# A change to a kernel

A Trainium2 kernel in Tile for eight cores. Each change is traced through the code before it is run; then its result is given, and at the end why.

## The inputs

From the reference program:

~~~python
kernel_name = 'mk_conv_seq_d1_conv_nchw64_c0af1e'
_drawn_inputs = setup_float32
def setup_float32(seed: int = 0):
    np.random.seed(seed)
    _w = jnp.asarray
    def _rec_inputs():
        import jax
        import jax.numpy as jnp
        _gk = jax.random.key(0)
        x = -0.000125 + 0.9999 * jax.random.normal(jax.random.fold_in(_gk, 1), (2, 64, 512, 512), jnp.float32)
        return x
    x = _rec_inputs()
    def _L0_conv_setup():
        import jax, jax.numpy as jnp
        import numpy as np
        from jax import lax
        _REC_LO = np.array([0.23037781330885523, 0.7148465705525415, 0.6308807679295904, -0.02798376941698385, -0.18703481171888114, 0.030841381835986965, 0.032883011666982945, -0.010597401784997278], dtype=np.float32)
        _DEC_LO = _REC_LO[::-1].copy()
        _DEC_HI = (_REC_LO * np.array([-1.0, 1.0] * 4, dtype=np.float32)).copy()
        _FLEN = 8
        _K = 0.1
        _LN_EPS = 1e-05
        def _dwt_last(x):
            pad = [(0, 0)] * (x.ndim - 1) + [(_FLEN - 1, _FLEN - 1)]
            xe = jnp.pad(x, pad, mode='symmetric')[..., 1:]
            L = xe.shape[-1]
            lhs = xe.reshape(-1, 1, L)
            rhs = jnp.stack([jnp.asarray(_DEC_LO[::-1]), jnp.asarray(_DEC_HI[::-1])])[:, None, :]
            y = lax.conv_general_dilated(lhs, rhs, window_strides=(2,), padding='VALID')
            y = y.reshape(x.shape[:-1] + (2, y.shape[-1]))
            return (y[..., 0, :], y[..., 1, :])
        def _dwt_axis(x, axis):
            x = jnp.swapaxes(x, axis, -1)
            a, d = _dwt_last(x)
            return (jnp.swapaxes(a, axis, -1), jnp.swapaxes(d, axis, -1))
        key = jax.random.key(0)
        k1, k2, k3 = jax.random.split(key, 3)
        B, C, H, W = (2, 64, 512, 512)
        x = jax.random.normal(k1, (B, C, H, W), dtype=jnp.float32)
        conv_w = jax.random.normal(k2, (C, C), dtype=jnp.float32) * (1.0 / np.sqrt(C))
        conv_b = jax.random.normal(k3, (C,), dtype=jnp.float32) * 0.01
        ln_w = jnp.ones((C,), dtype=jnp.float32)
        ln_b = jnp.zeros((C,), dtype=jnp.float32)
        return {'x': x, 'conv_w': conv_w, 'conv_b': conv_b, 'ln_w': ln_w, 'ln_b': ln_b}
    _L0_conv_all = _L0_conv_setup()
    _L0_conv_in = {k: v for k, v in _L0_conv_all.items() if k in ('conv_w', 'conv_b', 'ln_w', 'ln_b', )}
    del _L0_conv_all
    return {
        "x": x,
        "L0_conv_conv_w": _L0_conv_in["conv_w"],
        "L0_conv_conv_b": _L0_conv_in["conv_b"],
        "L0_conv_ln_w": _L0_conv_in["ln_w"],
        "L0_conv_ln_b": _L0_conv_in["ln_b"],
    }
def setup_float32(seed=0):
    import zlib
    import numpy as np
    out = dict(_drawn_inputs(seed))
    spreads = {'L0_conv_ln_w': (1.0, 0.2), 'L0_conv_ln_b': (0.0, 0.1)}
    factors = {'L0_conv_conv_b': 5.937}
    for name, (base, spread) in spreads.items():
        noise = np.random.default_rng([zlib.crc32(name.encode()), seed]).standard_normal(out[name].shape)
        drawn = base * np.exp(spread * noise) if base else spread * noise
        out[name] = jnp.asarray(drawn.astype(out[name].dtype))
    for name, factor in factors.items():
        out[name] = (out[name] * factor).astype(out[name].dtype)
    return out
def setup_inputs():
    return {k: jnp.asarray(v).astype(jnp.bfloat16) for k, v in setup_float32(0).items()}
~~~

## The kernel

This version passes the check below. Lines that stand in the diff are not repeated here, as marked.

~~~python
import numpy as np
import ml_dtypes
from concourse import mybir, bass
from concourse.libnrt import get_dma_mask_from_physical, logical_to_physical_core_id, PhysicalAddress
BF = mybir.dt.bfloat16
F32 = mybir.dt.float32
A = mybir.AluOpType
AF = mybir.ActivationFunctionType
NPBF = ml_dtypes.bfloat16
NU = 9
NR = 2 * NU
SETS = 2
ORD = [1, 4, 2, 6, 5, 3, 7]
NW = 259
REC_LO = np.array([0.23037781330885523, 0.7148465705525415, 0.6308807679295904, -0.02798376941698385,
                   -0.18703481171888114, 0.030841381835986965, 0.032883011666982945, -0.010597401784997278], np.float32)
DEC_HI = REC_LO * np.array([-1.0, 1.0] * 4, np.float32)
FLO = REC_LO
FHI = DEC_HI[::-1].copy()
def input_shard_spec():
    return {}
def _dwt_matrix(filt):
    m = np.zeros((512, NW), np.float32)
    for i in range(NW):
        for t in range(8):
            r = 2 * i - 6 + t
            if r < 0:
                r = -1 - r
            if r > 511:
                r = 1023 - r
            m[r, i] += filt[t]
    return m
def _resize_matrix():
    m = np.zeros((NW, 512), np.float32)
    for h in range(512):
        y = (h + 0.5) * NW / 512 - 0.5
        f = int(np.floor(y))
        t = y - f
        m[min(max(f, 0), NW - 1), h] += 1 - t
        m[min(max(f + 1, 0), NW - 1), h] += t
    return m
GT = [(0, 6), (6, 5), (11, 5)]
PERM = [1, 0] + list(range(2, NU))
COMBO = [(0, 0), (0, 1)] + [(1, j) for j in range(4)] + [(2, j) for j in range(2, 6)] + [(3, j) for j in range(4, 8)] + [(4, 6), (4, 7)]
def _unit_tables(n):
    lo, hi, res = _dwt_matrix(FLO), _dwt_matrix(FHI), _resize_matrix()
    r0 = 16 * (n % 32)
    xs = min(max(r0 - 8, 0), 480)
    hs = int(np.floor((r0 + 0.5) * NW / 512 - 0.5))
    ma = np.zeros((4, 32, 4, 2, 10), np.float32)
    for q in range(10):
        i = hs + q
        if not 0 <= i < NW:
            continue
        for f, m in enumerate((lo, hi)):
            col = m[:, i]
            assert np.abs(col[xs:xs + 32]).sum() >= np.abs(col).sum() * 0.9999
            for cc in range(4):
                ma[cc, :, cc, f, q] = col[xs:xs + 32]
    co = np.zeros((64, 2, 16, 2), np.float32)
    tot = np.zeros(16)
    for ci, (p, j) in enumerate(COMBO):
        for hh in range(2):
            i = hs + 2 * p + hh
            if not 0 <= i < NW:
                continue
            for h in range(2):
                co[:, hh, ci, h] = res[i, r0 + 2 * j + h]
                tot[2 * j + h] += res[i, r0 + 2 * j + h]
    assert np.allclose(tot, 1.0, atol=1e-5)
    return ma.reshape(128, 80), co.reshape(128, 32), (n // 32, xs, r0)
def _tables():
    tma = np.zeros((8, 128, NU, 80), np.float32)
    tco = np.zeros((8, 128, NU, 32), np.float32)
    tof = np.zeros((8, NU * 3), np.int32)
    cache = {}
    for pid in range(8):
        for u in range(NU):
            n = 63 if pid == 0 else (pid - 1) * NU + PERM[u]
            if n not in cache:
                cache[n] = _unit_tables(n)
            ma, co, of = cache[n]
            tma[pid, :, u] = ma
            tco[pid, :, u] = co
            tof[pid, 3 * u:3 * u + 3] = of
    return tma.reshape(8, 128, NU * 80), tco.reshape(8, 128, NU * 32), tof
def _band_w():
    lo, hi = _dwt_matrix(FLO), _dwt_matrix(FHI)
    wb = np.zeros((128, 2, 4, 2, 67), np.float32)
    for k in range(4):
        for w in range(128):
            l = lo[128 * k + w, 64 * k:64 * k + 67]
            g = hi[128 * k + w, 64 * k:64 * k + 67]
            wb[w, 0, k, 0], wb[w, 0, k, 1] = g, -g
            wb[w, 1, k, 0], wb[w, 1, k, 1] = l, l
    return wb
CH = [(0, 128), (128, 128), (256, 3)]
def _band_r():
    res = _resize_matrix()
    rw = np.zeros((128, 3, 512), np.float32)
    rng = []
    for a, (s, n) in enumerate(CH):
        rw[:n, a] = res[s:s + n]
# ... lines 104 to 109 stand in the diff
    x = ins["x"]
    pid = nc.partition_id()
    g = nc.gpsimd
    tma, tco, tof = _tables()
    rw, rng = _band_r()
    d_ma = nc.inline_tensor(tma.astype(NPBF), name="d_ma")
    d_co = nc.inline_tensor(tco.astype(NPBF), name="d_co")
    d_of = nc.inline_tensor(tof, name="d_of")
    d_wb = nc.inline_tensor(_band_w().reshape(128, -1).astype(NPBF), name="d_wb")
    d_rw = nc.inline_tensor(rw.reshape(128, -1).astype(NPBF), name="d_rw")
    selv = np.zeros((2, 64, 8, 8, 2), np.float32)
    for j in range(8):
        for h in range(2):
            selv[h, :, j, j, h] = 1.0 / 64
    d_sv = nc.inline_tensor(selv.reshape(128, 128).astype(NPBF), name="d_sv")
    lo2, hi2 = rng[2]
    NX = hi2 - lo2
    r3 = np.broadcast_to(rw[0:3, 2, lo2:hi2].T[None], (128, NX, 3)).reshape(128, NX * 3)
    d_r3 = nc.inline_tensor(np.ascontiguousarray(r3).astype(NPBF), name="d_r3")
    rsd = nc.dram_tensor("rsd", [NU, 8, 2, 512], BF, kind="Internal")
    cen = np.eye(64, dtype=np.float32) - 1.0 / 64
    d_ce = nc.inline_tensor(np.concatenate([cen, cen], 1).astype(NPBF), name="d_ce")
    arr = [[tc.alloc_semaphore(f"arr{s}_{r}") for r in range(1, 8)] for s in range(SETS)]
    credit = [[tc.alloc_semaphore(f"cr{s}_{r}") for r in range(1, 8)] for s in range(SETS)]
    got = [tc.alloc_semaphore(f"got{s}") for s in range(SETS)]
    NST = 4
    sent = [tc.alloc_semaphore(f"sent{j}") for j in range(NST)]
    from contextlib import ExitStack
    with ExitStack() as es:
        pool = es.enter_context(tc.sbuf_pool(name="sbuf", bufs=1))
        pxw = es.enter_context(tc.sbuf_pool(name="pxw", bufs=4))
        pxm = es.enter_context(tc.sbuf_pool(name="pxm", bufs=4))
        p2 = es.enter_context(tc.sbuf_pool(name="p2", bufs=2))
        p1 = es.enter_context(tc.sbuf_pool(name="p1", bufs=1))
        py = es.enter_context(tc.sbuf_pool(name="py", bufs=4))
        psa = es.enter_context(tc.psum_pool(name="psa", bufs=2))
        psu = es.enter_context(tc.psum_pool(name="psu", bufs=2))
        pse = es.enter_context(tc.psum_pool(name="pse", bufs=1))
        psb = es.enter_context(tc.psum_pool(name="psb", bufs=2))
        psv = es.enter_context(tc.psum_pool(name="psv", bufs=1))
        recv = [[pool.tile([128, 4, 512], BF, name=f"recv{s}_{r}") for r in range(1, 8)] for s in range(SETS)]
        stg = [pool.tile([128, 4, 512], BF, name=f"stg{j}") for j in range(NST)]
        ma = pool.tile([128, NU, 80], BF, name="ma")
        co = pool.tile([128, NU, 32], BF, name="co")
        of = pool.tile([1, NU * 3], mybir.dt.int32, name="of")
        wb = pool.tile([128, 2, 4, 2, 67], BF, name="wb")
        rwt = pool.tile([128, 2, 512], BF, name="rwt")
        sv = pool.tile([128, 8, 16], BF, name="sv")
        rt3 = pool.tile([128, NX, 3], BF, name="rt3")
        lnwh = pool.tile([128, 1], BF, name="lnwh")
        lnw = pool.tile([128, 1], F32, name="lnw")
        ce = pool.tile([64, 128], BF, name="ce")
        w64 = pool.tile([64, 64], BF, name="w64")
        wd1 = pool.tile([64, 64, 2], BF, name="wd1")
        wd2 = pool.tile([64, 2, 64], BF, name="wd2")
        cb = pool.tile([64, 1], BF, name="cb")
        w2 = pool.tile([128, 64], BF, name="w2")
        bd = pool.tile([128, 128], BF, name="bd")
        bc = pool.tile([128, 1], F32, name="bc")
        lnbh = pool.tile([128, 1], BF, name="lnbh")
        lnb = pool.tile([128, 1], F32, name="lnb")
        one = pool.tile([128, 1], F32, name="one")
        epst = pool.tile([128, 1], F32, name="epst")
        def setup_dma():
            q = nc.scalar
            q.dma_start(out=wb[:], in_=d_wb[:, :])
            q.dma_start(out=w64[:], in_=ins["L0_conv_conv_w"][:, :])
            q.dma_start(out=ce[:], in_=d_ce[:, :])
            q.dma_start(out=cb[:], in_=ins["L0_conv_conv_b"].rearrange("(c a) -> c a", a=1))
            q.dma_start(out=co[:], in_=d_co[bass.ds(pid, 1), :, :].rearrange("a p f -> (a p) f"))
            q.dma_start(out=rt3[:], in_=d_r3[:, :])
            q.dma_start(out=rwt[:], in_=d_rw[:, 0:1024])
            q.dma_start(out=sv[:], in_=d_sv[:, :])
            for h in range(2):
                q.dma_start(out=lnbh[64 * h:64 * h + 64], in_=ins["L0_conv_ln_b"].rearrange("(c a) -> c a", a=1))
                q.dma_start(out=lnwh[64 * h:64 * h + 64], in_=ins["L0_conv_ln_w"].rearrange("(c a) -> c a", a=1))
        def setup():
            nc.vector.memset(one[:], 1.0 + 1e-6)
            nc.vector.memset(epst[:], 1e-5)
            nc.vector.memset(bd[:], 0.0)
            for h in range(2):
                nc.vector.tensor_copy(wd1[:, :, h], w64[:])
                nc.vector.tensor_copy(wd2[:, h, :], w64[:])
            pw = psa.tile([128, 512], F32, name="pw", tag="a")
            nc.tensor.matmul(pw[:, 0:64], lhsT=wd1[:], rhs=ce[:, 0:64], start=True, stop=True)
            nc.vector.tensor_copy(w2[:], pw[:, 0:64])
            pw2 = psa.tile([128, 512], F32, name="pw2", tag="a")
            nc.tensor.matmul(pw2[:, 0:64], lhsT=wd2[:], rhs=ce[:, 0:64], start=True, stop=True)
            nc.vector.tensor_copy(bd[0:64, 0:64], pw2[0:64, 0:64])
            nc.vector.tensor_copy(bd[64:128, 64:128], pw2[64:128, 0:64])
            pw3 = psa.tile([128, 512], F32, name="pw3", tag="a")
            nc.tensor.matmul(pw3[:, 0:1], lhsT=ce[:], rhs=cb[:], start=True, stop=True)
            nc.vector.tensor_copy(bc[:], pw3[:, 0:1])
# ... lines 203 to 264 stand in the diff
                            lhs = P[:, k, 5 * f + p]
                            if k > 0 and f == 0:
                                nc.tensor.matmul(puv[:, :, 64 * k:64 * k + 3], lhsT=lhs, rhs=wb[:, f, k, :, 0:3], start=False, stop=False)
                                nc.tensor.matmul(puv[:, :, 64 * k + 3:64 * k + cols], lhsT=lhs, rhs=wb[:, f, k, :, 3:cols], start=False, stop=False)
                            else:
# ... lines 270 to 384 stand in the diff
            v = out.rearrange("b o (j two) w -> b two o j w", two=2)
            for two in range(2):
                nc.sync.dma_start(out=v[b, two, :, h0:h0 + 4, :], in_=t[64 * two:64 * two + 64])
        with tc.If(pid == 0) as cmp:
            def sig(rd, k):
                s = rd % SETS
                g.remote_sem_update_broadcast(credit[s][k], None, replica_group_size=8, release=[recv[s][k][:]])
# ... lines 392 to 417 stand in the diff
                    with tc.tile_critical(done={(got[s], 1): [recv[s][k]]}):
                        nc.sync.clobber_nop([nc.sync.lower_ap(recv[s][k][:])])
                        nc.sync.wait_ge(arr[s][k], 8 * (rd // SETS + 1)).then_inc(got[s], 1)
                    outd(k * NU + PERM[rd // 2], rd % 2, recv[s][k])
                    if i + D < len(seq):
                        sig(*seq[i + D])
        with cmp.Else():
            def off(u, t):
# ... lines 426 to 437 stand in the diff
                        for arm in g.switch_core_id(n=128):
                            me = arm.logical % 8
                            tgt = PhysicalAddress.from_phys(logical_to_physical_core_id(arm.logical - me))
                            if me == 0:
                                g.wait_ge(credit[s][0], 0)
                                continue
                            g.wait_ge(credit[s][me - 1], 2 * (rd // SETS + 1))
# ... lines 445 to 479 stand in the diff
                    g.wait_ge(credit[s][k], 2 * ((NR - s + SETS - 1) // SETS))
~~~

## The check

Each version is built for the chip and then run in the instruction-level simulator with its race detector on. The run must end, and the outputs must be finite and agree with the reference within bounds. A version can fail by a data race, a semaphore race, a deadlock, NaN or inf, wrong values, a read of memory that it has not written, or a refusal by the build. The simulator fills memory that was never written with NaN and refuses most reads of bytes that still belong to an earlier tile. Tile gives a tile its slot at its first write; tiles of one tag take their slots in the order in which the code first writes them, while other ready work may be reordered; a deadlock over slots is found when the kernel is built.

## Change 1, to the kernel above

~~~diff
--- before.py
+++ after.py
@@ -104,6 +104,55 @@
         nz = np.nonzero(np.abs(res[s:s + n]).sum(0))[0]
         rng.append((int(nz[0]), int(nz[-1]) + 1))
     return rw, rng
+PE, ACT, DVE, POOL, SP = "PE", "ACT", "DVE", "POOL", "SP"
+RES = {"xw": 4, "xm": 4, "G": 2, "a": 2, "P": 2, "u": 2, "e": 1, "s": 2, "q": 2, "T": 2, "b": 2, "v": 1,
+       "y": 4, "y2": 4, "R": 1, "st": 4}
+class Op:
+    pass
+class Sched:
+    def __init__(self):
+        self.ops = []
+    def op(self, u, eng, dur, fn, deps=(), lat=0.0, acq=(), rel=()):
+        o = Op()
+        o.u, o.fn, o.deps, o.lat, o.acq, o.rel = u, fn, list(deps), lat, acq, rel
+        o.eng = eng if isinstance(eng, dict) else {eng: dur}
+        o.flex = isinstance(eng, dict)
+        o.idx = len(self.ops)
+        o.done = None
+        self.ops.append(o)
+        return o
+    def emit(self):
+        free = dict.fromkeys((PE, ACT, DVE, POOL, SP), 0.0)
+        res = {k: [0.0] * n for k, n in RES.items()}
+        todo = list(self.ops)
+        order = []
+        while todo:
+            best = {}
+            for o in todo:
+                if o.u > todo[0].u + 4:
+                    break
+                if any(d.done is None for d in o.deps) or any(not res[r] for r in o.acq):
+                    continue
+                t0 = max([d.done + (0.15 if d.by != PE or PE not in o.eng else 0.0) for d in o.deps] + [min(res[r]) + 0.1 for r in o.acq] + [0.0])
+                for e, dur in o.eng.items():
+                    t = max(t0, free[e])
+                    key = (round(t, 2), o.u, o.idx)
+                    if e not in best or key < best[e][0]:
+                        best[e] = (key, o, t, dur)
+            e = min(best, key=lambda e: (best[e][2], best[e][2] + best[e][3]))
+            _, o, t, dur = best[e]
+            for r in o.acq:
+                res[r].remove(min(res[r]))
+            o.by = e
+            free[e] = t + dur
+            o.done = t + dur + o.lat
+            for r in o.rel:
+                res[r].append(o.done)
+            todo.remove(o)
+            order.append((t, len(order), o, e))
+        order.sort(key=lambda v: v[:2])
+        for _, _, o, e in order:
+            o.fn(e) if o.flex else o.fn()
 def kernel(tc, ins, outs):
     nc = tc.nc
     out = outs[0]
@@ -203,62 +252,78 @@
         def setup_late():
             nc.vector.tensor_copy(lnb[:], lnbh[:])
             nc.vector.tensor_copy(lnw[:], lnwh[:])
-        def load_w(b, xs, qs):
-            xw = []
-            for g0, gn in GT:
-                tl = pxw.tile([128, 6, 512], BF, name="xw")
-                src = x.rearrange("b (g cc) h w -> b cc h g w", cc=4)[bass.ds(b, 1), :, bass.ds(xs, 32), g0:g0 + gn, :]
-                for cc in range(4):
-                    qs[cc % len(qs)].dma_start(out=tl[32 * cc:32 * cc + 32, 0:gn], in_=src[0, cc])
-                xw.append(tl)
-            return xw
-        def load_m(b, r0):
-            xm = []
-            for hf in range(2):
-                tl = pxm.tile([128, 4, 512], BF, name="xm")
-                src = x[bass.ds(b, 1), :, bass.ds(r0 + 8 * hf, 8), :].rearrange("b c (j two) w -> b two c j w", two=2)
-                for h in range(2):
-                    nc.sync.dma_start(out=tl[64 * h:64 * h + 64], in_=src[0, h])
-                xm.append(tl)
-            return xm
+        def dma_w(tl, t, b, xs, qs):
+            g0, gn = GT[t]
+            src = x.rearrange("b (g cc) h w -> b cc h g w", cc=4)[bass.ds(b, 1), :, bass.ds(xs, 32), g0:g0 + gn, :]
+            for cc in range(4):
+                qs[cc % len(qs)].dma_start(out=tl[32 * cc:32 * cc + 32, 0:gn], in_=src[0, cc])
+        def dma_m(tl, hf, b, r0):
+            src = x[bass.ds(b, 1), :, bass.ds(r0 + 8 * hf, 8), :].rearrange("b c (j two) w -> b two c j w", two=2)
+            for h in range(2):
+                nc.sync.dma_start(out=tl[64 * h:64 * h + 64], in_=src[0, h])
+        def evac(e, o, i):
+            if e == ACT:
+                nc.scalar.activation(o, i, AF.Copy)
+            else:
+                nc.vector.tensor_copy(o, i)
         def build_g(u):
             G = p2.tile([128, 32, 64], BF, name="G")
             g.tensor_tensor(out=G[:], in0=w2[:, None, :].broadcast_to([128, 32, 64]),
                             in1=co[:, u, :, None].broadcast_to([128, 32, 64]), op=A.mult)
             return G
+        R50 = float(np.sqrt(50.0))
         class Unit:
-            def __init__(self, u, xw, emit):
-                self.u, self.xw, self.emit = u, xw, emit
-            def stage_a(self):
-                u, xw = self.u, self.xw
-                P = p2.tile([128, 4, 10, 64, 2], BF, name="P")
-                self.P = P
-                ei = 0
-                for t, (g0, gn) in enumerate(GT):
-                    for k in range(4):
+            pass
+        def unit_ops(sch, u, emit, load_w1, load_m, first=False):
+            U = Unit()
+            U.xw, U.xm, U.ys, U.y2, U.st = {}, {}, {}, {}, {}
+            op = sch.op
+            ein = {ACT: 0.43, DVE: 0.55}
+            def l_w(t):
+                U.xw[t] = pxw.tile([128, 6, 512], BF, name="xw")
+                load_w1(U.xw[t], t)
+            lw = [op(u, SP, 0.9 if first else 1.85, lambda t=t: l_w(t), lat=2.8, acq=["xw"]) for t in range(3)]
+            def l_m(hf):
+                U.xm[hf] = pxm.tile([128, 4, 512], BF, name="xm")
+                load_m(U.xm[hf], hf)
+            lm = [op(u, SP, 1.25, lambda hf=hf: l_m(hf), lat=3.0, acq=["xm"]) for hf in range(2)]
+            def mk_g():
+                U.G = build_g(u)
+            og = op(u, POOL, 4.5, mk_g, acq=["G"])
+            ae, ams, cms, dms = [], [], [], []
+            for t, (g0, gn) in enumerate(GT):
+                for k in range(4):
+                    h = {}
+                    def a_mm(t=t, k=k, gn=gn, h=h):
+                        if t == 0 and k == 0:
+                            U.P = p2.tile([128, 4, 10, 64, 2], BF, name="P")
                         pa = psa.tile([128, 512], F32, name="pa", tag="a")
+                        h["pa"] = pa
                         for gi in range(gn):
-                            nc.tensor.matmul(pa[:, 80 * gi:80 * gi + 80], lhsT=xw[t][:, gi, 128 * k:128 * k + 128],
+                            nc.tensor.matmul(pa[:, 80 * gi:80 * gi + 80], lhsT=U.xw[t][:, gi, 128 * k:128 * k + 128],
                                              rhs=ma[:, u, :], start=True, stop=True)
-                        o = P[:, k, :, 4 * g0:4 * (g0 + gn), :].rearrange("w f c h -> w c f h")
-                        i = pa[:, 0:80 * gn].rearrange("w (c f h) -> w c f h", f=10, h=2)
-                        if ei % 2 == 0:
-                            nc.scalar.activation(o, i, AF.Copy)
-                        else:
-                            nc.vector.tensor_copy(o, i)
-                        ei += 1
-                        yield
-            def stage_b(self):
-                P = self.P
-                s = p2.tile([128, 5, 256], BF, name="s")
-                sR = p2.tile([128, 5, NX], BF, name="sR")
-                self.s, self.sR = s, sR
-                pe = pse.tile([128, 512], F32, name="pe", tag="e")
-                pev = pe[:, 0:30].rearrange("m (p s w) -> m p s w", p=5, s=2)
-                R50 = float(np.sqrt(50.0))
-                for p in range(5):
-                    pu = psu.tile([128, 512], F32, name="pu", tag="u")
-                    puv = pu[:].rearrange("m (s w) -> m s w", s=2)
+                    m = op(u, PE, 0.055 * gn, a_mm, deps=[lw[t]] + ams[-1:], acq=["a"] + (["P"] if t == 0 and k == 0 else []),
+                           rel=["xw"] if k == 3 else [])
+                    ams.append(m)
+                    def a_ev(e, k=k, g0=g0, gn=gn, h=h):
+                        o = U.P[:, k, :, 4 * g0:4 * (g0 + gn), :].rearrange("w f c h -> w c f h")
+                        i = h["pa"][:, 0:80 * gn].rearrange("w (c f h) -> w c f h", f=10, h=2)
+                        evac(e, o, i)
+                    ae.append(op(u, ein, None, a_ev, deps=[m], rel=["a"]))
+            bms, mult = [], []
+            for p in range(5):
+                n = 256 if p < 4 else 271
+                h = {}
+                def b_mm(p=p, h=h):
+                    P = U.P
+                    if p == 0:
+                        U.s = p2.tile([128, 5, 256], BF, name="s")
+                        U.sR = p2.tile([128, 5, NX], BF, name="sR")
+                        pe = pse.tile([128, 512], F32, name="pe", tag="e")
+                        U.pev = pe[:, 0:30].rearrange("m (p s w) -> m p s w", p=5, s=2)
+                    pt = psu.tile([128, 512], F32, name="pu", tag="u")
+                    puv = pt[:].rearrange("m (s w) -> m s w", s=2)
+                    h["puv"] = puv
                     for k in range(4):
                         cols = 67 if k < 3 else 64
                         for f in range(2):
@@ -270,115 +335,128 @@
                                 nc.tensor.matmul(puv[:, :, 64 * k:64 * k + cols], lhsT=lhs, rhs=wb[:, f, k, :, 0:cols],
                                                  start=(k == 0 and f == 0), stop=(k == 3 and f == 1))
                             if k == 3:
-                                nc.tensor.matmul(pev[:, p], lhsT=lhs, rhs=wb[:, f, k, :, 64:67], start=(f == 0), stop=(f == 1))
-                    n = 256 if p < 4 else 271
-                    sq = p2.tile([128, 2, 272], BF, name="sq")
-                    q = p2.tile([128, 272], BF, name="q")
-                    ln = p2.tile([128, 272], F32, name="ln")
-                    nc.scalar.activation(sq[:, :, 0:256], puv, AF.Square, scale=R50)
+                                nc.tensor.matmul(U.pev[:, p], lhsT=lhs, rhs=wb[:, f, k, :, 64:67], start=(f == 0), stop=(f == 1))
+                bm = op(u, PE, 0.85, b_mm, deps=ae + bms[-1:], acq=["u"] + (["s", "e"] if p == 0 else []), rel=["P"] if p == 4 else [])
+                def b_sq(p=p, h=h):
+                    h["sq"] = p2.tile([128, 2, 272], BF, name="sq")
+                    h["q"] = p2.tile([128, 272], BF, name="q")
+                    h["ln"] = p2.tile([128, 272], F32, name="ln")
+                    nc.scalar.activation(h["sq"][:, :, 0:256], h["puv"], AF.Square, scale=R50)
                     if p == 4:
-                        nc.scalar.activation(sq[:, :, 256:271].rearrange("m s (p w) -> m p s w", w=3), pev, AF.Square, scale=R50)
-                    yield
-                    nc.vector.tensor_tensor(out=q[:, 0:n], in0=sq[:, 0, 0:n], in1=sq[:, 1, 0:n], op=A.add)
-                    yield
-                    nc.scalar.activation(ln[:, 0:n], q[:, 0:n], AF.Ln, bias=one[:])
-                    yield
-                    nc.scalar.activation(q[:, 0:n], ln[:, 0:n], AF.Exp, scale=-1.0)
-                    yield
-                    nc.vector.tensor_tensor(out=s[:, p], in0=puv[:, 0, :], in1=q[:, 0:256], op=A.mult)
-                qe = p1.tile([128, 5, 3], F32, name="qe")
-                me = p1.tile([128, 5, NX, 3], F32, name="me")
-                nc.vector.tensor_tensor(out=qe[:], in0=pev[:, :, 0, :], in1=q[:, 256:271].rearrange("m (p w) -> m p w", w=3), op=A.mult)
-                yield
-                nc.vector.tensor_tensor(out=me[:], in0=qe[:, :, None, :].broadcast_to([128, 5, NX, 3]),
+                        nc.scalar.activation(h["sq"][:, :, 256:271].rearrange("m s (p w) -> m p s w", w=3), U.pev, AF.Square, scale=R50)
+                bms.append(bm)
+                sqo = op(u, ACT, 0.48 if p < 4 else 0.58, b_sq, deps=[bm], acq=["q"])
+                ado = op(u, DVE, 0.2, lambda h=h, n=n: nc.vector.tensor_tensor(
+                    out=h["q"][:, 0:n], in0=h["sq"][:, 0, 0:n], in1=h["sq"][:, 1, 0:n], op=A.add), deps=[sqo])
+                lno = op(u, ACT, 0.4, lambda h=h, n=n: nc.scalar.activation(h["ln"][:, 0:n], h["q"][:, 0:n], AF.Ln, bias=one[:]), deps=[ado])
+                exo = op(u, ACT, 0.31, lambda h=h, n=n: nc.scalar.activation(h["q"][:, 0:n], h["ln"][:, 0:n], AF.Exp, scale=-1.0), deps=[lno])
+                def b_mul(p=p, h=h):
+                    nc.vector.tensor_tensor(out=U.s[:, p], in0=h["puv"][:, 0, :], in1=h["q"][:, 0:256], op=A.mult)
+                    if p == 4:
+                        U.qe = p1.tile([128, 5, 3], F32, name="qe")
+                        nc.vector.tensor_tensor(out=U.qe[:], in0=U.pev[:, :, 0, :],
+                                                in1=h["q"][:, 256:271].rearrange("m (p w) -> m p w", w=3), op=A.mult)
+                mult.append(op(u, DVE, 0.335 if p < 4 else 0.43, b_mul, deps=[exo], rel=["u", "q"] + (["e"] if p == 4 else [])))
+            def x_me():
+                U.me = p1.tile([128, 5, NX, 3], F32, name="me")
+                nc.vector.tensor_tensor(out=U.me[:], in0=U.qe[:, :, None, :].broadcast_to([128, 5, NX, 3]),
                                         in1=rt3[:, None, :, :].broadcast_to([128, 5, NX, 3]), op=A.mult)
-                yield
+            def x_red():
                 with nc.allow_low_precision(reason="bf16 matmul operand"):
-                    nc.vector.tensor_reduce(out=sR[:], in_=me[:], op=A.add, axis=mybir.AxisListType.X)
-            def back(self):
-                u, s, sR, G, xm = self.u, self.s, self.sR, self.G, self.xm
-                T = p2.tile([128, 2, 1024], BF, name="T")
-                for hf in range(2):
-                    for a, (c0, cn) in enumerate(CH[:2]):
+                    nc.vector.tensor_reduce(out=U.sR[:], in_=U.me[:], op=A.add, axis=mybir.AxisListType.X)
+            xme = op(u, DVE, 0.18, x_me, deps=[mult[4]])
+            xre = op(u, DVE, 0.18, x_red, deps=[xme])
+            te = {0: [], 1: []}
+            for hf in range(2):
+                for a in range(2):
+                    h = {}
+                    def c_mm(hf=hf, a=a, h=h):
+                        if hf == 0 and a == 0:
+                            U.T = p2.tile([128, 2, 1024], BF, name="T")
+                        c0, cn = CH[a]
                         pt = psb.tile([128, 512], F32, name="pt", tag="b")
+                        h["pt"] = pt
                         for idx, (p, lo_, ln_, dst) in enumerate(
                                 ((1, 2, 4, 0), (0, 0, 2, 0), (2, 6, 2, 2)) if hf == 0 else ((3, 10, 4, 0), (2, 8, 2, 0), (4, 14, 2, 2))):
-                            nc.tensor.matmul(pt[:, 128 * dst:128 * (dst + ln_)], lhsT=s[:, p, c0:c0 + cn],
-                                             rhs=G[:, 2 * lo_:2 * (lo_ + ln_), :], start=(idx == 0), stop=(idx == 2))
-                        if a == 0:
-                            nc.scalar.activation(T[:, a, 512 * hf:512 * hf + 512], pt[:], AF.Copy)
-                        else:
-                            nc.vector.tensor_copy(T[:, a, 512 * hf:512 * hf + 512], pt[:])
-                        yield
-                pv = psv.tile([128, 512], F32, name="pv", tag="v")
-                self.ys = []
-                pend = []
-                def flush(keep):
-                    while len(pend) > keep:
-                        kind, j, y, y2 = pend.pop(0)
-                        jj = j % 4
-                        if kind == 0:
-                            nc.vector.tensor_tensor(out=y2[:, jj - 1:jj + 1], in0=y[:, jj - 1:jj + 1], in1=y[:, jj - 1:jj + 1], op=A.mult)
-                        else:
-                            nc.tensor.matmul(pv[0:16, :], lhsT=sv[:, j, :], rhs=y2[:, jj, :], start=(j == 0), stop=(j == 7))
-                for hf in range(2):
-                    y = py.tile([128, 4, 512], BF, name="y")
-                    self.ys.append(y)
-                    y2 = p2.tile([128, 4, 512], BF, name="y2")
-                    for jj in range(4):
-                        j = 4 * hf + jj
+                            nc.tensor.matmul(pt[:, 128 * dst:128 * (dst + ln_)], lhsT=U.s[:, p, c0:c0 + cn],
+                                             rhs=U.G[:, 2 * lo_:2 * (lo_ + ln_), :], start=(idx == 0), stop=(idx == 2))
+                    cm = op(u, PE, 0.55, c_mm, deps=mult[0:3] + [og] if hf == 0 else mult[2:5] + [og] + cms[-1:],
+                            acq=["b"] + (["T"] if hf == 0 and a == 0 else []))
+                    cms.append(cm)
+                    def c_ev(e, hf=hf, a=a, h=h):
+                        evac(e, U.T[:, a, 512 * hf:512 * hf + 512], h["pt"][:])
+                    te[hf].append(op(u, {ACT: 0.48, DVE: 0.6}, None, c_ev, deps=[cm], rel=["b"]))
+            vm = []
+            for hf in range(2):
+                yo = []
+                for jj in range(4):
+                    j = 4 * hf + jj
+                    h = {}
+                    def d_mm(j=j, hf=hf, jj=jj, h=h):
+                        if jj == 0:
+                            U.ys[hf] = py.tile([128, 4, 512], BF, name="y")
                         pyt = psb.tile([128, 512], F32, name="pyt", tag="b")
-                        nc.tensor.matmul(pyt[:], lhsT=bd[:], rhs=xm[hf][:, jj, :], start=True, stop=False)
-                        for a, (c0, cn) in enumerate(CH[:2]):
+                        h["pyt"] = pyt
+                        nc.tensor.matmul(pyt[:], lhsT=bd[:], rhs=U.xm[hf][:, jj, :], start=True, stop=False)
+                        for a in range(2):
                             lo_, hi_ = rng[a]
-                            nc.tensor.matmul(pyt[:, lo_:hi_], lhsT=T[:, a, 128 * j:128 * j + 128], rhs=rwt[:, a, lo_:hi_],
+                            nc.tensor.matmul(pyt[:, lo_:hi_], lhsT=U.T[:, a, 128 * j:128 * j + 128], rhs=rwt[:, a, lo_:hi_],
                                              start=False, stop=False)
                         cs = [ci for ci in range(16) if COMBO[ci][1] == j]
                         for ci in cs:
-                            nc.tensor.matmul(pyt[:, lo2:hi2], lhsT=G[:, 2 * ci:2 * ci + 2, :], rhs=sR[:, COMBO[ci][0], :],
+                            nc.tensor.matmul(pyt[:, lo2:hi2], lhsT=U.G[:, 2 * ci:2 * ci + 2, :], rhs=U.sR[:, COMBO[ci][0], :],
                                              start=False, stop=(ci == cs[-1]))
-                        nc.scalar.activation(y[:, jj, :], pyt[:], AF.Identity, bias=bc[:])
-                        yield
-                        flush(4)
-                        if jj % 2 == 1:
-                            pend += [(0, j, y, y2), (1, j - 1, y, y2), (1, j, y, y2)]
-                flush(4)
-                yield
-                flush(2)
-                yield
-                flush(0)
-                yield
-                lv = p1.tile([16, 512], F32, name="lv")
-                rs = p1.tile([16, 512], BF, name="rs")
-                nc.scalar.activation(lv[:], pv[0:16, :], AF.Ln, bias=epst[0:16])
-                nc.scalar.activation(rs[:], lv[:], AF.Exp, scale=-0.5)
-                nc.sync.dma_start(out=rsd[u].rearrange("j h w -> (j h) w"), in_=rs[:])
-                R = p1.tile([128, 8, 512], BF, name="R")
+                    dm = op(u, PE, 0.62, d_mm, deps=te[hf] + [xre, lm[hf]] + dms[-1:], acq=["b"] + (["y"] if jj == 0 else []),
+                            rel=(["xm"] if jj == 3 else []) + (["G", "T", "s"] if j == 7 else []))
+                    dms.append(dm)
+                    def d_ev(e, hf=hf, jj=jj, h=h):
+                        if e == ACT:
+                            nc.scalar.activation(U.ys[hf][:, jj, :], h["pyt"][:], AF.Identity, bias=bc[:])
+                        else:
+                            nc.vector.tensor_scalar(U.ys[hf][:, jj, :], h["pyt"][:], bc[:], None, op0=A.add)
+                    yo.append(op(u, {ACT: 0.57, DVE: 0.62}, None, d_ev, deps=[dm], rel=["b"]))
+                for pr in range(2):
+                    def y_sq(hf=hf, pr=pr):
+                        U.y2[hf, pr] = py.tile([128, 2, 512], BF, name="y2", bufs=4)
+                        v = U.ys[hf][:, 2 * pr:2 * pr + 2]
+                        nc.vector.tensor_tensor(out=U.y2[hf, pr][:], in0=v, in1=v, op=A.mult)
+                    ysq = op(u, DVE, 0.6, y_sq, deps=yo[2 * pr:2 * pr + 2], acq=["y2"])
+                    def v_mm(hf=hf, pr=pr):
+                        if hf == 0 and pr == 0:
+                            U.pv = psv.tile([128, 512], F32, name="pv", tag="v")
+                        for i in range(2):
+                            j = 4 * hf + 2 * pr + i
+                            nc.tensor.matmul(U.pv[0:16, :], lhsT=sv[:, j, :], rhs=U.y2[hf, pr][:, i, :], start=(j == 0), stop=(j == 7))
+                    vm.append(op(u, PE, 0.53, v_mm, deps=[ysq] + vm[-1:], acq=["v"] if hf == 0 and pr == 0 else [], rel=["y2"]))
+            def r_ln():
+                U.lv = p1.tile([16, 512], F32, name="lv")
+                nc.scalar.activation(U.lv[:], U.pv[0:16, :], AF.Ln, bias=epst[0:16])
+            def r_ex():
+                U.rs = p1.tile([16, 512], BF, name="rs")
+                nc.scalar.activation(U.rs[:], U.lv[:], AF.Exp, scale=-0.5)
+            def r_wr():
+                nc.sync.dma_start(out=rsd[u].rearrange("j h w -> (j h) w"), in_=U.rs[:])
+            def r_rd():
+                U.R = p1.tile([128, 8, 512], BF, name="R")
                 for h in range(2):
-                    nc.sync.dma_start(out=R[64 * h:64 * h + 64], in_=rsd[u, None, :, h, :].broadcast_to([64, 8, 512]))
-                self.R = R
-                yield
-            def tail(self):
-                for hf in range(2):
-                    st = self.emit.buf(hf)
-                    for jj in (0, 2):
-                        nc.vector.tensor_tensor(out=st[:, jj:jj + 2], in0=self.ys[hf][:, jj:jj + 2],
-                                                in1=self.R[:, 4 * hf + jj:4 * hf + jj + 2], op=A.mult)
-                        yield
-                    nc.vector.tensor_scalar(st[:], st[:], lnw[:], lnb[:], op0=A.mult, op1=A.add)
-                    nc.vector.tensor_scalar(st[:], st[:], 0.0, None, op0=A.max)
-                    self.emit.done(hf, st)
-                    yield
-        def run(*gens):
-            work = [[gen, cnt, 0, off, end] for gen, cnt, off, end in gens if gen is not None]
-            while work:
-                w = min(work, key=lambda e: e[3] + (e[4] - e[3]) * (e[2] + 1) / e[1])
-                try:
-                    next(w[0])
-                    w[2] += 1
-                except StopIteration:
-                    work.remove(w)
-        NA, NF, NB, NT = 13, 23, 17, 7
+                    nc.sync.dma_start(out=U.R[64 * h:64 * h + 64], in_=rsd[u, None, :, h, :].broadcast_to([64, 8, 512]))
+            rl = op(u, ACT, 0.57, r_ln, deps=vm[-1:], rel=["v"])
+            rx = op(u, ACT, 0.52, r_ex, deps=[rl])
+            rw_ = op(u, SP, 0.3, r_wr, deps=[rx], lat=2.0)
+            rr = op(u, SP, 1.2, r_rd, deps=[rw_], lat=3.5, acq=["R"])
+            for hf in range(2):
+                mo = []
+                for pr in range(2):
+                    def t_mul(hf=hf, pr=pr):
+                        if pr == 0:
+                            U.st[hf] = emit.buf(u, hf)
+                        nc.vector.tensor_tensor(out=U.st[hf][:, 2 * pr:2 * pr + 2], in0=U.ys[hf][:, 2 * pr:2 * pr + 2],
+                                                in1=U.R[:, 4 * hf + 2 * pr:4 * hf + 2 * pr + 2], op=A.mult)
+                    mo.append(op(u, DVE, 0.6, t_mul, deps=[rr] + mo[-1:], acq=["st"] if pr == 0 else [],
+                                 rel=(["y"] if pr == 1 else []) + (["R"] if pr == 1 and hf == 1 else [])))
+                t1 = op(u, DVE, 0.72, lambda hf=hf: nc.vector.tensor_scalar(U.st[hf][:], U.st[hf][:], lnw[:], lnb[:], op0=A.mult, op1=A.add), deps=mo)
+                t2 = op(u, DVE, 0.6, lambda hf=hf: nc.vector.tensor_scalar(U.st[hf][:], U.st[hf][:], 0.0, None, op0=A.max), deps=[t1])
+                op(u, POOL, 0.5, lambda hf=hf: emit.done(u, hf, U.st[hf]), deps=[t2], lat=6.0, rel=["st"])
         def outd(n, hf, t):
             b = n // 32
             h0 = ((n % 32) * 16 + 8 * hf) // 2
@@ -392,26 +470,23 @@
             seq = [(rd, k - 1) for rd in range(NR) for k in ORD]
             D = 7 * SETS
             class Own:
-                def buf(self, hf):
+                def buf(self, u, hf):
                     return stg[hf]
-                def done(self, hf, st):
+                def done(self, u, hf, st):
                     outd(63, hf, st)
-            nc.scalar.preload_act_table_set("natural_log_exp_and_others")
-            nc.scalar.dma_start(out=ma[:], in_=d_ma[bass.ds(pid, 1), :, :].rearrange("a p f -> (a p) f"))
-            xw = load_w(1, 480, (nc.sync,))
-            xm = load_m(1, 496)
-            setup_dma()
-            setup()
-            setup_late()
-            with tc.manual_schedule(engines={mybir.EngineType.Pool}):
+            ET = mybir.EngineType
+            with tc.manual_schedule(engines={ET.Pool}):
                 for i in range(min(D, len(seq))):
                     sig(*seq[i])
-            own = Unit(0, xw, Own())
-            own.xm, own.G = xm, build_g(0)
-            run((own.stage_a(), NA, 0.0, 1.0))
-            run((own.stage_b(), NF, 0.0, 1.0))
-            run((own.back(), NB, 0.0, 1.0))
-            run((own.tail(), NT, 0.0, 1.0))
+            with tc.manual_schedule(engines={ET.PE, ET.Activation, ET.DVE, ET.SP}):
+                nc.scalar.preload_act_table_set("natural_log_exp_and_others")
+                nc.scalar.dma_start(out=ma[:], in_=d_ma[bass.ds(pid, 1), :, :].rearrange("a p f -> (a p) f"))
+                setup_dma()
+                setup()
+                setup_late()
+                sch = Sched()
+                unit_ops(sch, 0, Own(), lambda tl, t: dma_w(tl, t, 1, 480, (nc.sync,)), lambda tl, hf: dma_m(tl, hf, 1, 496))
+                sch.emit()
             with tc.manual_schedule(engines={mybir.EngineType.SP, mybir.EngineType.Pool}):
                 for i, (rd, k) in enumerate(seq):
                     s = rd % SETS
@@ -426,12 +501,10 @@
                 return nc.values_load(of[0:1, 3 * u + t:3 * u + t + 1], engines=[mybir.EngineType.SP], min_val=0, max_val=(1, 480, 496)[t],
                                       skip_runtime_bounds_check_because="table constants")
             class Snd:
-                def __init__(self, u):
-                    self.u = u
-                def buf(self, hf):
-                    return stg[(2 * self.u + hf) % NST]
-                def done(self, hf, st):
-                    rd = 2 * self.u + hf
+                def buf(self, u, hf):
+                    return stg[(2 * u + hf) % NST]
+                def done(self, u, hf, st):
+                    rd = 2 * u + hf
                     s = rd % SETS
                     sm = sent[rd % NST]
                     with tc.tile_critical(done={(sm, 8): [st] + recv[s]}):
@@ -445,35 +518,35 @@
                             m0 = get_dma_mask_from_physical(arm.pa.phys, tgt.phys)
                             mask = (0x00FF if me % 2 == 0 else 0xFF00) if m0 == 0xFFFF else m0
                             g.remote_dma(recv[s][me - 1][:], st[:], arr[s][me - 1], sm, pid=tgt.pnc, routing_id=tgt.rid, dma_engine_mask=mask)
-            units = [None] * NU
-            def prep_w(u):
-                units[u] = Unit(u, load_w(off(u, 0), off(u, 1), (nc.sync,)), Snd(u))
-            def prep_m(u):
-                units[u].xm = load_m(off(u, 0), off(u, 2))
-                units[u].G = build_g(u)
-            nc.scalar.preload_act_table_set("natural_log_exp_and_others")
-            nc.scalar.dma_start(out=ma[:], in_=d_ma[bass.ds(pid, 1), :, :].rearrange("a p f -> (a p) f"))
+            ET = mybir.EngineType
             n1 = (pid * NU + (PERM[0] - NU)).with_bounds(min_val=PERM[0], max_val=6 * NU + PERM[0])
             k1 = n1 % 32
             b1 = (n1 // 32).with_bounds(min_val=0, max_val=1)
-            units[0] = Unit(0, load_w(b1, (k1 * 16 - 8).with_bounds(min_val=8, max_val=472), (nc.sync, nc.scalar)), Snd(0))
-            setup_dma()
-            nc.sync.dma_start(out=of[:], in_=d_of[bass.ds(pid, 1), :])
-            units[0].xm = load_m(b1, (k1 * 16).with_bounds(min_val=16, max_val=480))
-            setup()
-            units[0].G = build_g(0)
-            setup_late()
-            ET = mybir.EngineType
+            xs1 = (k1 * 16 - 8).with_bounds(min_val=8, max_val=472)
+            r01 = (k1 * 16).with_bounds(min_val=16, max_val=480)
+            def lw1(u, tl, t):
+                if u == 0:
+                    dma_w(tl, t, b1, xs1, (nc.sync, nc.scalar))
+                    if t == 2:
+                        setup_dma()
+                        nc.sync.dma_start(out=of[:], in_=d_of[bass.ds(pid, 1), :])
+                        setup()
+                else:
+                    dma_w(tl, t, off(u, 0), off(u, 1), (nc.sync,))
+            def lm1(u, tl, hf):
+                if u == 0:
+                    dma_m(tl, hf, b1, r01)
+                    if hf == 1:
+                        setup_late()
+                else:
+                    dma_m(tl, hf, off(u, 0), off(u, 2))
             with tc.manual_schedule(engines={ET.PE, ET.Activation, ET.DVE, ET.Pool, ET.SP}):
-                def gen(i, f, *r):
-                    return (getattr(units[i], f)() if 0 <= i < NU else None,) + r
-                for u in range(NU + 3):
-                    if 1 <= u + 1 < NU:
-                        prep_w(u + 1)
-                    if 1 <= u - 1 < NU:
-                        prep_m(u - 1)
-                    run(gen(u, "stage_a", NA, 0.0, 1.0), gen(u - 1, "stage_b", NF, 0.0, 1.0),
-                        gen(u - 2, "back", NB, 0.0, 0.9), gen(u - 3, "tail", NT, 0.4, 1.0))
+                nc.scalar.preload_act_table_set("natural_log_exp_and_others")
+                nc.scalar.dma_start(out=ma[:], in_=d_ma[bass.ds(pid, 1), :, :].rearrange("a p f -> (a p) f"))
+                sch = Sched()
+                for u in range(NU):
+                    unit_ops(sch, u, Snd(), lambda tl, t, u=u: lw1(u, tl, t), lambda tl, hf, u=u: lm1(u, tl, hf), first=(u == 0))
+                sch.emit()
         with tc.tile_critical():
             for s in range(SETS):
                 for k in range(7):
~~~

### Trace

1. The diff, hunk by hunk.
- Line 104 hunk: adds `RES`, `Op` and `Sched`. `emit` list-schedules ops by modelled time and calls their closures in sorted start order.
- Line 203 hunk: `load_w`/`load_m` become `dma_w`/`dma_m`. `Unit` loses its generators, and `unit_ops` creates ops for xw, xm, G, P and psa tag "a". Evacuations become flexible between ACT and DVE.
- Line 270 hunk: stage b (tags u, e, s, sR, sq, q, ln, qe, me), stage c (T, tag b), stage d (y, pyt), y2 as four tiles of [128,2,512], pv, lv, rs, rsd, R and the tail into `stg`.
- Line 392 hunk: the core 0 arm runs its setup, then one unit through `Sched`.
- Lines 426 and 445 hunks: `Snd` takes u. On the other cores `setup_dma`, the `of` load, `setup` and `setup_late` move into the closures `lw1` and `lm1`.

2. Space. y2 was 2 slots of 4*512*2 = 4096 bytes and is now 4 slots of 2048, so 8192 bytes either way. PSUM slots are 2+2+1+2+1 = 8, which is all eight banks. No growth here.

3. Can emission put a consumer before its producer? In `emit`, `t0` is at least `d.done` for every listed dep and at least `min(res[r]) + 0.1` for every acquired resource. Durations are positive, so `order.sort(key=lambda v: v[:2])` keeps every listed edge. The unlisted edges are what remain to be examined.

4. T: `c_mm` for hf 0, a 1 has no dep on a 0, and only a 0 creates `U.T`. Could a 1's evacuation run first, while T is held? Both need `og`, which acquires G. G has 2 slots and is released by the same op as T (`["G", "T", "s"] if j == 7`). G of unit u therefore implies that unit u-2 gave up T at least 4.5 earlier. T is free, and a 0 goes first by its lower idx.

5. Tail order. After hf 0 pr 0, DVE takes hf 1 pr 0, because hf 0 pr 1 carries the 0.15 penalty. With no other work between, hf 0 pr 1 then precedes hf 1 pr 1, so R's release comes after all four reads. hf 0 also reaches `t2` first, so `done` goes out in round order.

6. PSUM groups. `pe` starts at f == 0 and ends at f == 1 for each p, in its own columns, and the chain `bms[-1:]` keeps those groups sequential. `pv` stays one group chained through `vm[-1:]`. pyt is opened and closed inside one closure. Two groups open at once in one bank and quadrant cannot both use `start=True`, since the second start would clear the first group's bits, as the Trainium skill's PSUM page states; none is interleaved within a bank here.

7. New operands. `nc.vector.tensor_scalar(U.ys[hf][:, jj, :], h["pyt"][:], bc[:], None, op0=A.add)` has one PSUM tensor input and an SBUF scalar, with bf16 output to SBUF. That is legal for VectorE. `build_g` on Pool reads only SBUF.

8. Moved setup on core 0: `setup_dma()`, `setup()` and `setup_late()` are called before `sch.emit()`. w2 and co are written, in code order, ahead of `build_g(0)`. That arm is ordered.

9. Moved setup on cores 1 to 7. `build_g` reads `in0=w2[...]` and `in1=co[:, u, ...]`. The writer of w2 is `nc.vector.tensor_copy(w2[:], pw[:, 0:64])` in `setup`; the writer of co is a DMA in `setup_dma`. Both are now called only from `lw1` under `if u == 0` and `if t == 2`. Does `og` of unit 0 come after that closure? Its definition is `og = op(u, POOL, 4.5, mk_g, acq=["G"])`, with no deps.

10. Running `emit` for the first trips. Every slot starts at 0.0, so an acquirer's `t0` is 0.1.
- Trip 1: SP offers lw[0] at 0.1 ending 1.0; POOL offers og of unit 0 at 0.1 ending 4.6. The engine choice takes SP, the smaller end. lw[0] starts at 0.1.
- Trip 2: SP offers lw[1] at 1.0; POOL offers og at 0.1. POOL wins.
- Trip 3: lw[1] at 1.0 (`first` gives 0.9 each). Trip 4: lw[2] at 1.9.
Sorted starts are lw[0] 0.1, og 0.1, lw[1] 1.0, lw[2] 1.9.

11. The closures are therefore called as `l_w(0)`, `mk_g`, `l_w(1)`, `l_w(2)`. `mk_g` issues the G multiply on Pool with w2 and co having no earlier write in the program. The pool declarations `w2 = pool.tile([128, 64], BF, name="w2")` and `co = pool.tile(...)` write nothing, and the old code called `setup()` before `units[0].G = build_g(0)`. Dependencies follow traced order, so the later writes become writes after this read; nothing makes the read wait for them. Unit 0's G is built from bytes never written, on every schedule.

12. Other moved reads. `of` is loaded in lw[2] at 1.9; lm[0] and lm[1] of unit 0 take SP at 2.8 and 4.05 by their lower u, and unit 1's loads with `off(1, ...)` follow. wb, bd, sv, `one` and `epst` are written at 1.9. The first `a_mm` needs lw[0] done at 0.1+0.9+2.8 = 3.8 plus 0.15. Unit 1's og starts at 4.7, after setup. Only unit 0's G is early.

13. Weighing. The resource model and the PSUM groups hold up in the places traced. The read of w2 and co by `build_g(0)` ahead of any write is certain on seven cores and is met at the first Pool compute. NaN in G, and from there in y, would be its consequence, but the unwritten read itself comes first. The forecast is a failure by a read of memory never written.

Verdict before the run: it reads memory that it has not written, or goes out of bounds (chance of passing: 3 in 100).

### Result

The version read memory that it had not written, or went out of bounds.

~~~text
concourse.bass_interp.WorkerFailure: Worker process crashed during simulation: 2 (exit code 1), 3 (exit code 1), 4 (exit code 1), 6 (exit code 1), 7 (exit code 1), 8 (exit code 1)
Worker 2 raised RuntimeError: Attempt to read data for sbuf tensor w2_166 (id: 38) accessed memory that's uninitialized
(The other workers' errors are in this exception's `raised`, and on stderr.)
~~~

## Trying a fix

Step 11 found it: worker 2's unwritten `w2_166` is the `w2` that `build_g(0)` reads ahead of `setup`. Unit 0's `og` needs the `lw[2]` edge; every unit needs its own, or unit 1's free `og` would fill the vacated start at 0.1.

~~~diff
--- before.py
+++ after.py
@@ -290,5 +290,5 @@
             def mk_g():
                 U.G = build_g(u)
-            og = op(u, POOL, 4.5, mk_g, acq=["G"])
+            og = op(u, POOL, 4.5, mk_g, deps=lw[2:], acq=["G"])
             ae, ams, cms, dms = [], [], [], []
             for t, (g0, gn) in enumerate(GT):
~~~

Unit 0's `lw[2]` starts at 1.9 and is done at 5.6, so its `og` starts at 5.75, after the writes of `w2` and `co`. Later units load in order, so their `og` ops follow in order too. G's two slots meet no cycle, since `lw` never waits for G. The risk is a shifted order in the list schedule or a race that the early stop hid; the resource edges make both less likely. Chance of passing: 77 in 100.

The patched version passed the check.

The pass confirms that tracing `setup` before unit 0's `og` cures the unwritten read; the patched version was not run on a chip. The edge is wider than needed: the list schedule now places later units' G, and core 0's, after their own loads, which `build_g` does not read. Calling `setup_dma` and `setup` before `sch.emit()`, as core 0 does, would serve too; `setup` alone would not, since `setup_dma` writes `co` and the tiles that `setup` reads. "`lw` never waits for G" is false: through xw, P and s it waits on earlier units' G.

## Why change 1 failed

The deciding rule comes from the code: `emit` keeps only the edges listed in `deps` or implied by `acq`, and Tile takes its dependencies from the traced order. Before the change, plain program order protected the read, with `setup()` called before `units[0].G = build_g(0)`.

A chip would be harmed too: unit 0's G would be a product of leftover SBUF bytes, since no write precedes the read (not run).

The trace in hindsight. Steps 9 to 11 decided it. The result confirms the unwritten `w2`. `co` has the same defect in the code, but the one printed error does not name it; the patched version orders both.

One number in step 12 is false: "Unit 1's og starts at 4.7". Pool becomes free at 0.1 + 4.5 = 4.6 and the second G slot is available from 0.1, so the start is 4.6. The conclusion that only unit 0's G is early still holds. Step 11's "no earlier write in the program" is too wide: the core 0 arm, traced first, also writes `w2` and `co`, but the other seven cores do not run that arm.

Step 13's "certain on seven cores" follows from the code; the message lists six crashed workers, without 1 and 5. Worker 1 is likely core 0; why 5 is absent is not shown. The NaN in G was not reached.

To carry over. When setup writes move into closures that a scheduler reorders, check that every op reading those tiles is placed behind the op that writes them, by a listed dependency, by another edge or by its computed start time, as the reads of `of` are. Compute the start times of ops that have no deps.
